# A change to a kernel

A Trainium2 kernel in raw Bass. Each change is traced through the code before it is run; then its result is given, and at the end why.

## The inputs

From the reference program:

~~~python
kernel_name = 'mk_decoder_postln_d2_seqx_r8_5637a0'
~~~

The reference program's inputs, by name, type and shape:

~~~text
x: float32 [32, 64, 128]
ctx_1024: float32 [32, 64, 128]
mask_BxS2_bf1: bool [32, 64]
L0_attn_Wq: float32 [128, 128]
L0_attn_bq: float32 [128]
L0_attn_Wk: float32 [128, 128]
L0_attn_bk: float32 [128]
L0_attn_Wv: float32 [128, 128]
L0_attn_bv: float32 [128]
L0_xattn_Wq: float32 [128, 128]
L0_xattn_bq: float32 [128]
L0_xattn_Wk: float32 [128, 128]
L0_xattn_bk: float32 [128]
L0_xattn_Wv: float32 [128, 128]
L0_xattn_bv: float32 [128]
L0_xattn_Wo: float32 [128, 128]
L0_xattn_bo: float32 [128]
L0_ffn_Wq: float32 [128, 128]
L0_ffn_bq: float32 [128]
L0_ffn_Wk: float32 [128, 128]
L0_ffn_bk: float32 [128]
L0_ffn_Wv: float32 [128, 128]
L0_ffn_bv: float32 [128]
L0_ffn_Wo: float32 [128, 128]
L0_ffn_bo: float32 [128]
L0_ffn_Wg: float32 [128, 8]
L0_ffn_bg: float32 [8]
L0_ffn_W1: float32 [8, 128, 512]
L0_ffn_b1: float32 [8, 512]
L0_ffn_W2: float32 [8, 512, 128]
L0_ffn_b2: float32 [8, 128]
L1_attn_w_qkv: float32 [128, 384]
L1_attn_b_qkv: float32 [384]
L1_attn_w_out: float32 [128, 128]
L1_attn_b_out: float32 [128]
L1_xattn_Wq: float32 [128, 128]
L1_xattn_bq: float32 [128]
L1_xattn_Wk: float32 [128, 128]
L1_xattn_bk: float32 [128]
L1_xattn_Wv: float32 [128, 128]
L1_xattn_bv: float32 [128]
L1_xattn_Wo: float32 [128, 128]
L1_xattn_bo: float32 [128]
L1_xattn_g0: float32 [128]
L1_xattn_b0: float32 [128]
L1_xattn_g1: float32 [128]
L1_xattn_b1: float32 [128]
L1_ffn_router_w: float32 [8, 128]
L1_ffn_w_gate: float32 [8, 256, 128]
L1_ffn_w_up: float32 [8, 256, 128]
L1_ffn_w_down: float32 [8, 128, 256]
~~~

## The kernel

This version passes the check below. Parts that the changes do not touch are left out, as marked.

~~~python
from contextlib import ExitStack
import concourse.bass as bass
from concourse import mybir
F32 = mybir.dt.float32
F16 = mybir.dt.float16
BF16 = mybir.dt.bfloat16
U8 = mybir.dt.uint8
ALU = mybir.AluOpType
ACT = mybir.ActivationFunctionType
AX = mybir.AxisListType.X
P = 128
D = 128
SEQ = 64
BATCH = 32
TOKENS = BATCH * SEQ
CHUNK = 512
TILES = CHUNK // P
SEQS = CHUNK // SEQ
SLOTS = 2
ITERS = TOKENS // (CHUNK * SLOTS)
HEADS = 16
HD = D // HEADS
PAIRS = HEADS // 2
GROUPS = 4
E = 8
D0 = 512 // P
F1 = 256 // P
BANKS = 5
Y_BANKS, PV_BANKS = 2, 1
VRING = 2
H_RING, T_RING = 4, 3
VSTEP = 188
VBACK = 60
VW = 32 + PAIRS * (VSTEP + 1)
EPS = 1e-5
MHA_SCALE = float(HD) ** -0.5
ONE_SCALE = (0.125, float(D) ** -0.5)
MASKED = -1e8
LINKS = 152
W_ONE = {(0, "q"): 0, (0, "k"): 1, (0, "v"): 2, (1, "q"): 3, (1, "k"): 4, (1, "v"): 5, (1, "o"): 6}
W_MHA = {(m, w): 7 + 4 * m + n for m in range(3) for n, w in enumerate("qkvo")}
NPROJ = 19
# ... lines 43 to 49 left out
NW = W_DN1 + E * F1 * D
R_ONE = {(0, "v"): 0, (1, "v"): 1, (1, "o"): 2}
R_MHA = {(m, w): 3 + 2 * m + n for m in range(3) for n, w in enumerate("vo")}
R_G0 = 9 * D
R_B2 = R_G0 + E
NR = R_B2 + D
C_ONE = {(0, "q"): 0, (0, "k"): 1, (1, "q"): 2, (1, "k"): 3}
C_MHA = {(m, w): 4 + 2 * m + n for m in range(3) for n, w in enumerate("qk")}
C_B1 = 10
C_PART = C_B1 + E * D0
NC = C_PART + 2
K_ID, K_PERM, K_CROSS, K_ROPE, K_SIGN = 0, 128, 256, 384, 448
K_IOTA = K_SIGN + 1
K_LN = K_IOTA + E
NK = K_LN + 4 * D
S_SEL, S_ONES, NS = 0, PAIRS * D, PAIRS * D + D
def row_of(h, i):
    p, j = h % 2, h // 2
    return 64 * (j // 4) + 32 * p + 4 * i + j % 4
def vcol_of(h, i):
    return 64 * (h % 2) + 8 * (h // 2) + i
def step(pe, latency):
    return ("step", (pe, latency))
def tr_steps(name, s):
    yield ("bank", ("T", name, s))
    yield ("split", ("T", name, s))
    yield step(0.9, 1.8)
# ... lines 77 to 97 left out
def prepare_steps(m, s):
    if m == 1:
        yield ("bank", ("mk", m, s))
        yield ("split", ("mk", m, s))
    yield ("bank", ("mq", m, s))
    yield ("split", ("mq", m, s))
    yield step(0.7, PREP[m])
# ... lines 105 to 135 left out
def enter_steps(s):
    yield from tr_steps("c", s)
    for m in (0, 2):
        yield ("bank", ("mk", m, s))
        yield ("split", ("mk", m, s))
    yield step(1.3, 1.0)
    yield from tr_steps("x0", s)
    yield from single_steps(0, s)
    yield step(0, 1.3)
    yield from tr_steps("x1", s)
    yield from prepare_steps(0, s)
# ... lines 147 to 192 left out
        yield step(1.7 * (n >= 3), MHA_PAUSE)
def ffn_steps(f, s):
    inner = (D0, F1)[f]
    total = E * inner
    for n in range(total + FLAG):
        i = s * total + n
        if n < total:
            yield ("bank", ("up", f, i))
            if f == 1:
                yield ("bank", ("ga", f, i))
            yield ("ring", ("h", f, i))
        if n >= FLAG and (n - FLAG) % inner == 0:
            yield ("acc", ("y", f, (i - FLAG) // inner))
        yield step(0.65 * (n < total) * (1 + f) + 0.67 * (n >= FLAG), 0)
MHA_PAUSE = 0.8
HEAVY = [("mha", 0), ("ffn", 0), ("mha", 1), ("mha", 2), ("ffn", 1)]
PREP = (9.5, 13.0, 9.5)
SLOW = 1.2
def schedule():
    make = {"mha": mha_steps, "ffn": ffn_steps, "enter": enter_steps, "between": between_steps}
    def steps_of(key):
        found, marks = [], {}
        for kind, x in make[key[0]](*key[1:]):
            if kind == "step":
                found.append(x)
            elif kind == "mark":
                marks[x] = len(found) - 1
        return found, marks
    heavy, chains = [[] for _ in range(SLOTS)], [[] for _ in range(SLOTS)]
    for s in range(SLOTS):
        for k, (kind, number) in enumerate(HEAVY):
            key = (kind, number, s)
            found, _ = steps_of(key)
            if kind == "mha":
                needs = {0: [(k, s, "ready")]}
                gives = {len(found) - 1: ((k, s, "done"), 2.2)}
            else:
                needs = {0: [(k, s, "input")], (D0, F1)[number] + FLAG - 1: [(k, s, "ready")]}
                gives = {len(found) - 1: ((k, s, "done"), 1.4)}
            same = [n for n in range(k) if HEAVY[n][0] == kind]
            if s:
                needs[0].append((k, 0, "done"))
            elif same:
                needs[0].append((same[-1], 1, "done"))
            if k == len(HEAVY) - 1:
                needs[0].append((k - 1, 1, "done"))
            for n, (pe, latency) in enumerate(found):
                heavy[s].append((key, pe, latency, needs.get(n, []), gives.get(n)))
        for k in range(-1, len(HEAVY)):
            key = ("enter", s) if k < 0 else ("between", k, s)
            found, marks = steps_of(key)
            at = {n: mark for mark, n in marks.items()}
            for n, (pe, latency) in enumerate(found):
                latency *= SLOW
                needs = [(k, s, "done")] if n == 0 and k >= 0 else []
                gives = ((k + 1, s, "ready"), latency) if n == len(found) - 1 else (at[n], latency) if n in at else None
                chains[s].append((key, pe, latency, needs, gives))
    order, done, now = [], {}, 0.0
    programs, at, free = [*chains, *heavy], [0] * 4, [0.0] * 4
    while any(at[n] < len(x) for n, x in enumerate(programs)):
        ready = []
        for n, x in enumerate(programs):
            if at[n] < len(x) and all(need in done for need in x[at[n]][3]):
                rank = n if n < SLOTS else n + (SLOTS if x[at[n]][0][0] == "ffn" else 0)
                ready.append((max([free[n]] + [done[need] for need in x[at[n]][3]]), rank, n))
        start = max(now, min(ready)[0])
        n = min((rank, n) for time, rank, n in ready if time <= start)[1]
        key, pe, latency, _, gives = programs[n][at[n]]
        order.append(key)
        now = start + pe
        at[n], free[n] = at[n] + 1, now + latency
        if gives:
            done[gives[0]] = now + gives[1]
    live, plan = {}, []
    for key in order:
        if key not in live:
            live[key] = make[key[0]](*key[1:])
        for x in live[key]:
            if x[0] == "step":
                break
            if x[0] != "mark":
# ... lines 274 to 277 left out
FLAG = 3
class Signal:
    def __init__(self, sem, steps, inc=1, base=0):
        self.sem, self.steps, self.inc, self.base = sem, list(steps), inc, base
        self.at = {x: n for n, x in enumerate(self.steps)}
    def after(self, it, step):
        return it * (len(self.steps) * self.inc) + (self.base + (self.at[step] + 1) * self.inc)
    def before(self, it, step):
        return it * (len(self.steps) * self.inc) + (self.base + self.at[step] * self.inc)
def build(nc, t):
    order, plan = schedule()
# ... lines 289 to 297 left out
    with ctx:
        def sb(name, shape, dt):
            return ctx.enter_context(nc.sbuf_tensor(name, shape, dt))
        def sem(name):
            return ctx.enter_context(nc.semaphore(name))
# ... lines 303 to 311 left out
        half = sb("half", [P, TILES], F32)
        mk_bias = sb("mk_bias", [P, SLOTS, SEQS], F32)
        mk8 = sb("mk8", [P, SLOTS, SEQS], U8)
        seq_any = sb("seq_any", [P, SLOTS, SEQS], F32)
        xs = sb("xs", [P, SLOTS, TILES, D], F32)
        ys = sb("ys", [P, SLOTS, TILES, D], F32)
        os_ = ys[:].rearrange("p s t d -> p s (t d)")
        zs = sb("zs", [P, SLOTS, TILES, D], F32)
        qs = zs[:].rearrange("p s t d -> p s (t d)")
        xt = sb("xt", [P, SLOTS, 2, CHUNK], F16)
        ct = sb("ct", [P, SLOTS, 2, CHUNK], F16)
        qh = sb("qh", [P, SLOTS, 2, CHUNK], F16)
        kh = sb("kh", [P, SLOTS, 2, CHUNK], F16)
        oh = kh
        qstack = sb("qstack", [P, SLOTS, GROUPS, CHUNK], F16)
        kstack = sb("kstack", [P, SLOTS, 2, GROUPS * SEQS, 2, SEQ], F16)
        vm = sb("vm", [P, VRING, 2, 2, VW], F16)
        r32 = {kind: sb(f"r32_{kind}", [P, n, CHUNK], F32) for kind, n in ring_size.items()}
        rhl = {kind: sb(f"rhl_{kind}", [P, n, 2, CHUNK], F16) for kind, n in ring_size.items()}
        rden = sb("rden", [P, 2, 256], F32)
        mx = sb("mx", [P, SLOTS, TILES, HEADS], F32)
        mhl = sb("mhl", [P, 2, P], BF16)
        mt = sb("mt", [P, 2, P], BF16)
        amask = sb("amask", [P, SLOTS, CHUNK], BF16)
        kmask8 = sb("kmask8", [P, SLOTS, CHUNK], U8)
        stats = sb("stats", [P, SLOTS, TILES, 6], F32)
        mv = sb("mv", [P, SLOTS, TILES, 2], F32)
# ... lines 339 to 346 left out
        psum = [ctx.enter_context(nc.psum_tensor(f"bank{i}", [P, CHUNK], F32)) for i in range(BANKS + Y_BANKS + PV_BANKS)]
        kd = [[nc.dram_tensor(f"k_scratch{m}{s}", [P, GROUPS, CHUNK], F16, kind="Internal").ap() for s in range(SLOTS)] for m in range(3)]
        qd = [nc.dram_tensor(f"q_scratch{s}", [P, GROUPS, CHUNK], F16, kind="Internal").ap() for s in range(SLOTS)]
        in_stack = [kstack[:, s].rearrange("p v g u t -> p (v g u t)").bitcast(F32) for s in range(SLOTS)]
        in_ring = [r32["h"][:].rearrange("p r c -> p (r c)"), rhl["h"][:].rearrange("p r k c -> p (r k c)").bitcast(F32)]
        half_att = W_UP0 // 2
        part0, part1 = (W_GA1 - W_UP0) // 4, (NW - W_GA1) // 3
        pieces = [(n * half_att, half_att, in_ring[n][:, 0:half_att]) for n in range(2)]
        pieces += [(W_UP0 + n * part0, part0, in_stack[n // 2][:, n % 2 * part0:(n % 2 + 1) * part0]) for n in range(4)]
        pieces += [(W_GA1 + n * part1, part1, in_ring[n % 2][:, 0:part1]) for n in range(3)]
        ATTENTION_PIECES, MIXTURE0_PIECES, SPLIT_BY_TWO = 2, 6, 7
        biases_f32 = r32["t"][:].rearrange("p r c -> p (r c)")[:, 0:NR]
        consts_f32 = rhl["t"][:].rearrange("p r k c -> p (r k c)").bitcast(F32)[:, 0:NS]
        consts_in = sem("consts_in")
        stage_in = [sem(f"stage_in{i}") for i in range(len(pieces))]
        rot_done, w_hi, w_lo = sem("rot_done"), sem("w_hi"), sem("w_lo")
        small_prep, pool_prep, pool_split = sem("small_prep"), sem("pool_prep"), sem("pool_split")
        dve_link = sem("dve_link")
        pool_cleared = sem("pool_cleared")
        aggr_turn = sem("aggr_turn")
        prep_link = sem("prep_link")
        chunk_in = [Signal(sem(f"chunk_in{s}"), ["in"], 48) for s in range(SLOTS)]
        stored = [Signal(sem(f"stored{s}"), range(1), 16, base=1) for s in range(SLOTS)]
        home, all_read, first = {}, [], 0
        for steps, size in ((banks, BANKS), (ys_, Y_BANKS), (pvs, PV_BANKS)):
            for n in range(size):
                b, mine = first + n, steps[n::size]
                full, read = Signal(sem(f"bank_full{b}"), mine), Signal(sem(f"bank_read{b}"), mine, base=1)
                all_read.append(read)
                home.update({x: (psum[b], full, read) for x in mine})
            first += size
        hi = Signal(sem("split_hi"), splits)
        from_sbuf = [x for x in splits if x[0] in ("p", "mo") or x[:2] in (("q", 0), ("k", 0), ("mk", 0))]
        lo = Signal(sem("split_lo"), from_sbuf)
        r_hi = Signal(sem("hidden_hi"), rings["h"])
        r_lo = {kind: Signal(sem(f"ring_lo_{kind}"), rings[kind]) for kind in "ht"}
        ends = {r: (("pv", r[1], r[2] // 2) if r[0] == "t" else ("y", r[1], r[2] // (D0, F1)[r[1]])) for r in rings["t"] + rings["h"]
                if (r[0] == "t" and r[2] % 2 and r[3]) or (r[0] == "h" and (r[2] + 1) % (D0, F1)[r[1]] == 0)}
        r_used = {kind: Signal(sem(f"ring_used_{kind}"), [r for r in rings[kind] if r not in ends]) for kind in "ht"}
        f32_ready = [Signal(sem(f"f32_ready{s}"), [("mk", 0), ("q", 0), ("k", 0), ("p", 0), ("mo", 0), ("p", 1), ("mo", 1), ("mo", 2)]) for s in range(SLOTS)]
        smax = [Signal(sem(f"softmax_max{s}"), range(2)) for s in range(SLOTS)]
        sexp = [Signal(sem(f"softmax_exp{s}"), range(2)) for s in range(SLOTS)]
        k_stored = [[Signal(sem(f"k_stored{m}{s}"), range(1), 64) for s in range(SLOTS)] for m in range(3)]
        q_stored = [Signal(sem(f"q_stored{s}"), range(3), 64) for s in range(SLOTS)]
        k_in = [Signal(sem(f"k_stacked{s}"), range(3), 64) for s in range(SLOTS)]
        k_back = [Signal(sem(f"k_back{s}"), range(1), 32) for s in range(SLOTS)]
        zs_free = [Signal(sem(f"context_used{s}"), range(1), base=1) for s in range(SLOTS)]
        ctx_in = [Signal(sem(f"ctx_in{s}"), ["in"], 16) for s in range(SLOTS)]
        q_in = [Signal(sem(f"q_stacked{s}"), range(3), 16) for s in range(SLOTS)]
        halves3 = [(m, h) for m in range(3) for h in range(n_tiles // 2)]
        max_split = Signal(sem("max_split"), [(m, i) for m in range(3) for i in range(n_tiles)])
        v_hi = Signal(sem("v_hi"), [(m, i) for m in range(3) for i in range(n_tiles)])
        den_ln = Signal(sem("den_ln"), halves3)
        den_done = Signal(sem("den_reciprocal"), halves3)
        variance = [Signal(sem(f"variance{s}"), lns) for s in range(SLOTS)]
        rstd_done = [Signal(sem(f"rstd{s}"), lns) for s in range(SLOTS)]
        normed = [Signal(sem(f"normalised{s}"), lns[:2] + ["x1"] + lns[2:]) for s in range(SLOTS)]
        masks_ready = [Signal(sem(f"masks_ready{s}"), range(1)) for s in range(SLOTS)]
        gate_in = [Signal(sem(f"gate_shifted{s}"), range(2)) for s in range(SLOTS)]
        gate_exp = [Signal(sem(f"gate_exp{s}"), range(2)) for s in range(SLOTS)]
        gate_stack = [Signal(sem(f"gate_stack{s}"), range(1)) for s in range(SLOTS)]
        block = ctx.enter_context(nc.Block())
        def full_of(name):
            return home[name][1]
        def read_of(name):
            return home[name][2]
        def full_sem(name):
            return full_of(name).sem
        def full_value(it, name):
            return full_of(name).after(it, name)
        def read_sem(name):
            return read_of(name).sem
        def read_value(it, name):
            return read_of(name).after(it, name)
        def free_sem(name):
            return read_of(name).sem
        def free_value(it, name):
            return read_of(name).before(it, name)
        def split_sem(name):
            return lo.sem if name in lo.at else read_sem(name)
        def split_value(it, name):
            return lo.after(it, name) if name in lo.at else read_value(it, name)
        def used_sem(r):
            return full_sem(ends[r]) if r in ends else r_used[r[0]].sem
        def used_value(it, r):
            return full_value(it, ends[r]) if r in ends else r_used[r[0]].after(it, r)
        def place(r):
            return r_lo[r[0]].at[r] % ring_size[r[0]]
        def stood_there(r):
            n = r_lo[r[0]].at[r] - ring_size[r[0]]
            return rings[r[0]][n] if n >= 0 else None
        def link_value(it):
            links[0] += 1
            return it * LINKS + links[0]
        def bank_of(name):
            return home[name][0]
        def run(it, programs):
            live = {}
            for key in order:
                if key not in live:
                    live[key] = programs[key[0]](it, *key[1:])
                next(live[key])
            for program in live.values():
                assert next(program, "ended") == "ended"
        def flat(buf, s):
            return buf[:, s].rearrange("p t d -> p (t d)")
        def tiled(ap, n=TILES):
            return ap.rearrange("p (t d) -> p t d", t=n)
        def spread(ap, n):
            return ap.unsqueeze(2).broadcast_to([ap.shape[0], ap.shape[1], n])
        def repeat(ap, n):
            return ap.unsqueeze(1).broadcast_to([ap.shape[0], n, ap.shape[1]])
        def v_dst(i, k, p):
            return vm[64 * p:64 * p + 64, i % VRING, k, :, 32 * p:32 * p + PAIRS * (VSTEP + 1)].rearrange(
                "q s (j w) -> q s j w", j=PAIRS)[:, :, :, 0:4 * HD:4]
        def v_src(name, p):
            return bank_of(name)[64 * p:64 * p + 64, 0:128].rearrange("q (s j i) -> q s j i", s=2, i=HD)
        single_dst = {"v": qstack, "q": qh, "k": kh, "p": kh, "o": oh}
        @block.sync
        def _(sp):
            for n in range(ATTENTION_PIECES):
                o, c, staged = pieces[n]
                sp.dma_start(staged, t["weights"][:, o:o + c]).then_inc(stage_in[n], 16)
            sp.dma_start(kc[:], t["consts"]).then_inc(consts_in, 16)
            sp.dma_start(cb[:], t["col_bias"]).then_inc(consts_in, 16)
            sp.dma_start(consts_f32, t["consts16"]).then_inc(consts_in, 16)
            sp.dma_start(biases_f32, t["row_bias"]).then_inc(consts_in, 16)
            for s in range(SLOTS):
                sp.sem_inc(zs_free[s].sem, 1)
                sp.sem_inc(stored[s].sem, 1)
            with sp.Fori(0, ITERS) as it:
                for s in range(SLOTS):
                    base = it * (SLOTS * CHUNK) + s * CHUNK
                    sp.wait_ge(zs_free[s].sem, zs_free[s].before(it, 0))
                    sp.dma_start(zs[:, s], t["ctx"][bass.ds(base, CHUNK), :].rearrange("(t p) d -> p t d", p=P)).then_inc(ctx_in[s].sem, 16)
                for s in range(SLOTS):
                    base = it * (SLOTS * CHUNK) + s * CHUNK
                    sp.wait_ge(stored[s].sem, stored[s].before(it, 0))
                    sp.dma_start(kmask8[:, s], t["mask_row"][:, bass.ds(base, CHUNK)].broadcast_to([P, CHUNK])).then_inc(chunk_in[s].sem, 16)
                    sp.dma_start(mk8[:, s], t["mask_cols"][:, bass.ds(it * (SLOTS * SEQS) + s * SEQS, SEQS)]).then_inc(chunk_in[s].sem, 16)
                    sp.dma_start(xs[:, s], t["x"][bass.ds(base, CHUNK), :].rearrange("(t p) d -> p t d", p=P)).then_inc(chunk_in[s].sem, 16)
                def by_parts(scratch):
                    return scratch.rearrange("(ui a b) g t -> a b ui g t", a=2, b=2)
                def store_k(m, src, s):
                    for a in range(2):
                        for b in range(2):
                            sp.dma_start(by_parts(kd[m][s])[a, b], src[:, s, a]).then_inc(k_stored[m][s].sem, 16)
                def store_q(s):
                    for b in range(2):
                        for a in range(2):
                            sp.dma_start(by_parts(qd[s])[a, b], qh[:, s, b]).then_inc(q_stored[s].sem, 16)
                def stack_k(m, s):
                    for u in range(4):
                        sp.dma_start(kstack[32 * u:32 * u + 32, s, u // 2, :, u % 2, :],
                                     kd[m][s][32 * u:32 * u + 32].rearrange("r g (s k) -> r (g s) k", k=SEQ)).then_inc(k_in[s].sem, 16)
                def stack_q(s):
                    sp.dma_start(qstack[:, s], qd[s]).then_inc(q_in[s].sem, 16)
# ... lines 504 to 533 left out
        def _(pe):
            mm = nc.tensor.matmul
            def prod3(out, left, right, first=True, last=True, check=False):
                mm(out, left(0), right(0), start=first, stop=False, skip_group_check=check)
                mm(out, left(0), right(1), start=False, stop=False, skip_group_check=check)
                return mm(out, left(1), right(0), start=False, stop=last, skip_group_check=check)
            def weight(col, n=D):
                return lambda k: w[:, k, col:col + n]
            def cols(buf, s, a, n):
                return lambda k: buf[:, s, k, a:a + n]
            def transposed(it, name, src, eye=K_ID):
                pe.wait_ge(free_sem(name), free_value(it, name))
                o = bank_of(name)
                for i in range(TILES):
                    last = nc.tensor.transpose(o[:, i * P:(i + 1) * P], src[:, i, :], kc[:, eye:eye + P])
                last.then_inc(full_sem(name), 1)
            def token_major(it, name, src, s, col, bias, n=D):
                pe.wait_ge(free_sem(name), free_value(it, name))
                o = bank_of(name)
                for i in range(TILES):
                    out = o[:, i * n:(i + 1) * n]
                    last = prod3(out, cols(src, s, i * P, P), weight(col, n), last=bias is None)
                    if bias is not None:
                        last = mm(out, ones_rows[:], rb[:, bias:bias + n], start=False, stop=True)
                last.then_inc(full_sem(name), 1)
            def feature_major(it, name, col, src, s):
                pe.wait_ge(free_sem(name), free_value(it, name))
                prod3(bank_of(name)[:], weight(col), lambda k: src[:, s, k]).then_inc(full_sem(name), 1)
            def input_t(it, name, src, after, s):
                pe.wait_ge(normed[s].sem, normed[s].after(it, after))
                transposed(it, ("T", name, s), src[:, s])
                yield
            def single(it, a, tname, s):
                pe.wait_ge(split_sem(("T", tname, s)), split_value(it, ("T", tname, s)))
                for x in "qk":
                    feature_major(it, (x, a, s), W_ONE[a, x] * D, xt, s)
                token_major(it, ("v", a, s), xt, s, W_ONE[a, "v"] * D, R_ONE[a, "v"] * D)
                yield
                pe.wait_ge(split_sem(("k", a, s)), split_value(it, ("k", a, s)))
                pe.wait_ge(free_sem(("s", a, s)), free_value(it, ("s", a, s)))
                o = bank_of(("s", a, s))
                for i in range(TILES):
                    last = prod3(o[:, i * P:(i + 1) * P], cols(qh, s, i * P, P), cols(kh, s, i * P, P))
                last.then_inc(full_sem(("s", a, s)), 1)
                yield
                yield
                yield
                pe.wait_ge(split_sem(("p", a, s)), split_value(it, ("p", a, s)))
                pe.wait_ge(free_sem(("pt", a, s)), free_value(it, ("pt", a, s)))
                o = bank_of(("pt", a, s))[:].bitcast(F16)
                for k in range(2):
                    for i in range(TILES):
                        c = k * CHUNK + i * P
                        last = nc.tensor.transpose(o[:, c:c + P], kh[:, s, k, i * P:(i + 1) * P], ident16[:])
                last.then_inc(full_sem(("pt", a, s)), 1)
                yield
                pe.wait_ge(read_sem(("pt", a, s)), read_value(it, ("pt", a, s)))
                pe.wait_ge(free_sem(("o", a, s)), free_value(it, ("o", a, s)))
                o = bank_of(("o", a, s))
                for i in range(TILES):
                    v, pt = cols(qstack, s, i * P, P), cols(qh, s, i * P, P)
                    last = prod3(o[:, i * P:(i + 1) * P], *((v, pt) if a else (pt, v)))
                last.then_inc(full_sem(("o", a, s)), 1)
                if a:
                    yield
                    pe.wait_ge(split_sem(("o", a, s)), split_value(it, ("o", a, s)))
                    token_major(it, ("wo", a, s), oh, s, W_ONE[a, "o"] * D, R_ONE[a, "o"] * D)
                yield
            def prepare(it, m, tname, s):
                pe.wait_ge(split_sem(("T", tname, s)), split_value(it, ("T", tname, s)))
                if m == 1:
                    feature_major(it, ("mk", m, s), W_MHA[m, "k"] * D, xt, s)
                feature_major(it, ("mq", m, s), W_MHA[m, "q"] * D, xt, s)
                yield
# ... lines 608 to 621 left out
            def make_gates(it, f, tname, s):
# ... lines 623 to 640 left out
                yield
            def mha(it, m, s):
                src_kv = xt if m == 1 else ct
                def values_of(i):
# ... lines 645 to 658 left out
                def scores(i):
# ... lines 660 to 665 left out
                    for hb in range(2):
                        pe.wait_ge(free_sem(("n", m, i, hb)), free_value(it, ("n", m, i, hb)))
                        o = bank_of(("n", m, i, hb))
                        for gi in range(2):
                            for b in range(2):
                                c0 = (i % TILES) * P + b * SEQ
                                g = 2 * hb + gi
                                keys = kstack[:, s, :, g * SEQS + c0 // SEQ].rearrange("p v u k -> p v (u k)")
                                out = o[b * SEQ:(b + 1) * SEQ, gi * 256:(gi + 1) * 256]
                                last = mm(out, qstack[:, s, g, c0:c0 + SEQ], keys, start=True, stop=m > 0)
# ... lines 676 to 678 left out
                def maxima_t(i):
                    pe.wait_ge(max_split.sem, max_split.after(it, (m, i)))
                    pe.wait_ge(free_sem(("mt", m, i)), free_value(it, ("mt", m, i)))
                    o = bank_of(("mt", m, i))[:].bitcast(BF16)
                    nc.tensor.transpose(o[:, 0:P], mhl[:, i % 2, :], identb[:]).then_inc(full_sem(("mt", m, i)), 1)
                def scores_t(i, b):
# ... lines 685 to 690 left out
                    for j in range(PAIRS):
                        vp, g = j // 4, j % 4
                        out = o[:, j * SEQ:(j + 1) * SEQ]
                        mm(out, kstack[:, s, vp, g * SEQS + c0 // SEQ].rearrange("p u k -> p (u k)"), qstack[:, s, g, c0:c0 + SEQ], start=True, stop=False)
                        last = mm(out, negsel[:, j, :], mt[:, i % 2, b * SEQ:(b + 1) * SEQ], start=False, stop=True)
                    last.then_inc(full_sem(("t", m, i, b)), 1)
# ... lines 697 to 721 left out
                for n in range(TILES + 3):
# ... lines 723 to 739 left out
                    yield
            def ffn(it, f, s):
                inner = (D0, F1)[f]
                total = E * inner
# ... lines 744 to 770 left out
            def enter(it, s):
                pe.wait_ge(ctx_in[s].sem, ctx_in[s].after(it, "in"))
                transposed(it, ("T", "c", s), zs[:, s])
                yield
                pe.wait_ge(split_sem(("T", "c", s)), split_value(it, ("T", "c", s)))
                for m in (0, 2):
                    feature_major(it, ("mk", m, s), W_MHA[m, "k"] * D, ct, s)
                yield
                pe.wait_ge(chunk_in[s].sem, chunk_in[s].after(it, "in"))
                transposed(it, ("T", "x0", s), xs[:, s])
                yield
                yield from single(it, 0, "x0", s)
                yield
                yield from input_t(it, "x1", xs, "l0", s)
                yield from prepare(it, 0, "x1", s)
# ... lines 786 to 810 left out
            with pe.Fori(0, ITERS) as it:
                run(it, {"enter": enter, "between": between, "mha": mha, "ffn": ffn})
        @block.scalar
        def _(act):
            go = nc.scalar.activation
            def split_hi(it, name, dst, bias=None, f32=None):
                if f32 is None:
                    act.wait_ge(full_sem(name), full_value(it, name))
                    f32 = bank_of(name)[:]
                if bias is None:
                    go(dst, f32, ACT.Copy).then_inc(hi.sem, 1)
                else:
                    go(dst, f32, ACT.Identity, bias=cb[:, bias:bias + 1]).then_inc(hi.sem, 1)
            def transposed_hi(it, name, dst, s):
                split_hi(it, ("T", name, s), dst[:, s, 0])
                yield
            def single(it, a, s):
                split_hi(it, ("v", a, s), qstack[:, s, 0])
                for x, dst, f32 in (("q", qh, qs), ("k", kh, os_)):
                    if a == 0:
                        act.wait_ge(f32_ready[s].sem, f32_ready[s].after(it, (x, 0)))
                        stacked = k_stored[2 if x == "q" else 0][s]
                        act.wait_ge(stacked.sem, stacked.after(it, 0))
                        split_hi(it, (x, a, s), dst[:, s, 0], f32=f32[:, s])
                    else:
                        split_hi(it, (x, a, s), dst[:, s, 0], bias=C_ONE[a, x])
                yield
                act.wait_ge(smax[s].sem, smax[s].after(it, a))
                for i in range(TILES):
                    tile = os_[:, s, i * P:(i + 1) * P]
                    last = go(tile, tile, ACT.Exp, bias=sm[:, s, 1, i:i + 1], scale=ONE_SCALE[a], accum_out=sm[:, s, 2, i:i + 1])
                last.then_inc(sexp[s].sem, 1)
                yield
                act.wait_ge(f32_ready[s].sem, f32_ready[s].after(it, ("p", a)))
                split_hi(it, ("p", a, s), kh[:, s, 0], f32=os_[:, s])
                yield
                yield
                name = ("pt", a, s)
                act.wait_ge(full_sem(name), full_value(it, name))
                go(qh[:, s].rearrange("p k t -> p (k t)"), bank_of(name)[:].bitcast(F16), ACT.Copy).then_inc(read_sem(name), 1)
                yield
                if a:
                    split_hi(it, ("o", a, s), oh[:, s, 0])
                    yield
                yield
            def prepare(it, m, s):
                if m == 1:
                    split_hi(it, ("mk", m, s), kh[:, s, 0], bias=C_MHA[m, "k"])
                if m == 2:
                    act.wait_ge(full_sem(("mq", m, s)), full_value(it, ("mq", m, s)))
                    c = C_MHA[m, "q"]
                    go(qs[:, s], bank_of(("mq", m, s))[:], ACT.Identity, bias=cb[:, c:c + 1])
                split_hi(it, ("mq", m, s), qh[:, s, 0], bias=C_MHA[m, "q"])
                yield
# ... lines 865 to 883 left out
            def make_gates(it, f, s):
# ... lines 885 to 891 left out
                if f == 0:
                    name = ("gt", s)
                    act.wait_ge(full_sem(name), full_value(it, name))
                    go(gtr[:, s], bank_of(name)[:].bitcast(F16)[:, 0:CHUNK], ACT.Copy).then_inc(read_sem(name), 1)
                    yield
                yield
            def mha(it, m, s):
                def place_v(i):
                    name = ("mv", m, i)
                    act.wait_ge(full_sem(name), full_value(it, name))
                    old = (m, i - VRING) if i >= VRING else (m - 1, n_tiles + i - VRING)
                    if old[0] >= 0:
                        act.wait_ge(used_sem(("t", *old, 1)), used_value(it, ("t", *old, 1)))
                    for p in range(2):
                        last = go(v_dst(i, 0, p), v_src(name, p), ACT.Copy)
                    last.then_inc(v_hi.sem, 1)
                for n in range(TILES + 3):
# ... lines 909 to 944 left out
                    yield
            def ffn(it, f, s):
                total = E * (D0, F1)[f]
                for n in range(total + FLAG):
# ... lines 949 to 968 left out
            def enter(it, s):
                yield from transposed_hi(it, "c", ct, s)
                act.wait_ge(f32_ready[s].sem, f32_ready[s].after(it, ("mk", 0)))
                split_hi(it, ("mk", 0, s), kh[:, s, 0], f32=qs[:, s])
                split_hi(it, ("mk", 2, s), qh[:, s, 0], bias=C_MHA[2, "k"])
                yield
                yield from transposed_hi(it, "x0", xt, s)
                yield from single(it, 0, s)
                yield
                yield from transposed_hi(it, "x1", xt, s)
                yield from prepare(it, 0, s)
            def between(it, k, s):
# ... lines 981 to 999 left out
                else:
                    yield
                    base = it * (SLOTS * CHUNK) + s * CHUNK
                    act.wait_ge(normed[s].sem, normed[s].after(it, "l5"))
                    act.dma_start(t["out"][bass.ds(base, CHUNK), :].rearrange("(t p) d -> p t d", p=P), xs[:, s]).then_inc(stored[s].sem, 16)
                    yield
            for n, (o, c, staged) in enumerate(pieces[:SPLIT_BY_TWO]):
# ... lines 1007 to 1011 left out
            with act.Fori(0, ITERS) as it:
                nc.scalar.preload_act_table_set(EXP_LN)
                run(it, {"enter": enter, "between": between, "mha": mha, "ffn": ffn})
        @block.vector
        def _(dve):
            v = nc.vector
            def split_lo(it, name, dst, bias=None, f32=None):
                dve.wait_ge(hi.sem, hi.after(it, name))
                if f32 is not None:
                    v.tensor_tensor(dst[:, 1], f32, dst[:, 0], ALU.subtract).then_inc(lo.sem, 1)
                elif bias is None:
                    v.tensor_tensor(dst[:, 1], bank_of(name)[:], dst[:, 0], ALU.subtract).then_inc(read_sem(name), 1)
                else:
                    v.scalar_tensor_tensor(dst[:, 1], bank_of(name)[:], cb[:, bias:bias + 1], dst[:, 0], ALU.add, ALU.subtract).then_inc(read_sem(name), 1)
            def transposed_lo(it, name, dst, s):
                split_lo(it, ("T", name, s), dst[:, s])
                yield
            def norm_stats(it, name, s, src):
                for i in range(TILES):
                    last = v.bn_stats(stats[:, s, i, :], src[:, s, i, :])
                last.then_inc(dve_link, 1)
                dve.wait_ge(dve_link, link_value(it))
                dve.sem_inc(aggr_turn, 1)
                for i in range(TILES):
                    last = v.bn_aggr(mv[:, s, i, :], stats[:, s, i, :])
                last.then_inc(dve_link, 1)
                dve.wait_ge(dve_link, link_value(it))
                v.tensor_scalar(ve[:, s, :], mv[:, s, :, 1], EPS, None, ALU.add).then_inc(variance[s].sem, 1)
            def norm_apply(it, name, s, src, dst, affine=None):
                dve.wait_ge(rstd_done[s].sem, rstd_done[s].after(it, name))
                for i in range(TILES):
                    last = v.tensor_scalar(dst[:, s, i, :], src[:, s, i, :], mv[:, s, i, 0:1], rstd[:, s, i:i + 1], ALU.subtract, ALU.mult)
                if affine is not None:
                    c = K_LN + affine * D
                    last.then_inc(dve_link, 1)
                    dve.wait_ge(dve_link, link_value(it))
                    v.tensor_tensor(dst[:, s], dst[:, s], repeat(kc[:, c:c + D], TILES), ALU.mult).then_inc(dve_link, 1)
                    dve.wait_ge(dve_link, link_value(it))
                    last = v.tensor_tensor(dst[:, s], dst[:, s], repeat(kc[:, c + D:c + 2 * D], TILES), ALU.add)
                last.then_inc(normed[s].sem, 1)
            def residual_norm(it, name, step, s):
                step = (*step, s)
                dve.wait_ge(full_sem(step), full_value(it, step))
                v.tensor_tensor(flat(ys, s), bank_of(step)[:], flat(xs, s), ALU.add).then_inc(read_sem(step), 1)
                dve.wait_ge(read_sem(step), read_value(it, step))
                norm_stats(it, name, s, ys)
                yield
                norm_apply(it, name, s, ys, xs)
                yield
            def single(it, a, s):
                if a == 0:
                    for x, dst in (("q", qs), ("k", os_)):
                        dve.wait_ge(full_sem((x, 0, s)), full_value(it, (x, 0, s)))
                        c = C_ONE[0, x]
                        v.scalar_tensor_tensor(tiled(dst[:, s], SEQS), tiled(bank_of((x, 0, s))[:], SEQS), cb[:, c:c + 1],
                                               repeat(kc[:, K_ROPE:K_ROPE + SEQ], SEQS), ALU.add, ALU.mult).then_inc(read_sem((x, 0, s)), 1)
                        dve.wait_ge(read_sem((x, 0, s)), read_value(it, (x, 0, s)))
                        dve.sem_inc(f32_ready[s].sem, 1)
                split_lo(it, ("v", a, s), qstack[:, s])
                for x, dst, f32 in (("q", qh, qs), ("k", kh, os_)):
                    if a == 0:
                        split_lo(it, (x, a, s), dst[:, s], f32=f32[:, s])
                    else:
                        split_lo(it, (x, a, s), dst[:, s], bias=C_ONE[a, x])
                yield
                name = ("s", a, s)
                dve.wait_ge(full_sem(name), full_value(it, name))
                if a == 0:
                    dve.wait_ge(split_sem(("k", a, s)), split_value(it, ("k", a, s)))
                v.tensor_tensor(tiled(os_[:, s]), tiled(bank_of(name)[:]), repeat(kc[:, K_CROSS:K_CROSS + P], TILES), ALU.add).then_inc(read_sem(name), 1)
                dve.wait_ge(read_sem(name), read_value(it, name))
                v.reduce_max(sm[:, s, 0, :], tiled(os_[:, s]), AX).then_inc(dve_link, 1)
                dve.wait_ge(dve_link, link_value(it))
                v.tensor_scalar(sm[:, s, 1, :], sm[:, s, 0, :], -ONE_SCALE[a], None, ALU.mult).then_inc(smax[s].sem, 1)
                yield
                dve.wait_ge(sexp[s].sem, sexp[s].after(it, a))
                v.reciprocal(sm[:, s, 3, :], sm[:, s, 2, :]).then_inc(dve_link, 1)
                dve.wait_ge(dve_link, link_value(it))
                v.tensor_tensor(tiled(os_[:, s]), tiled(os_[:, s]), spread(sm[:, s, 3, :], P), ALU.mult).then_inc(f32_ready[s].sem, 1)
                yield
                split_lo(it, ("p", a, s), kh[:, s], f32=os_[:, s])
                yield
                yield
                if a == 0:
                    yield from residual_norm(it, "l0", ("o", 0), s)
                else:
                    split_lo(it, ("o", a, s), oh[:, s])
                    yield
                    name = ("wo", a, s)
                    dve.wait_ge(full_sem(name), full_value(it, name))
                    v.tensor_tensor(flat(zs, s), bank_of(name)[:], flat(xs, s), ALU.add).then_inc(read_sem(name), 1)
                    dve.wait_ge(read_sem(name), read_value(it, name))
                    dve.sem_inc(normed[s].sem, 1)
                    yield
            def masks(it, s):
                dve.wait_ge(chunk_in[s].sem, chunk_in[s].after(it, "in"))
                v.tensor_copy(os_[:, s], kmask8[:, s]).then_inc(dve_link, 1)
                dve.wait_ge(dve_link, link_value(it))
                v.reduce_max(seq_any[:, s], tiled(os_[:, s], SEQS), AX).then_inc(dve_link, 1)
                dve.wait_ge(dve_link, link_value(it))
                v.tensor_tensor(tiled(os_[:, s], SEQS), tiled(os_[:, s], SEQS), spread(seq_any[:, s], SEQ), ALU.subtract).then_inc(dve_link, 1)
                dve.wait_ge(dve_link, link_value(it))
                v.tensor_scalar(amask[:, s], os_[:, s], -MASKED / MHA_SCALE, None, ALU.mult)
                v.tensor_tensor(mk_bias[:, s], mk8[:, s], seq_any[:, s], ALU.subtract).then_inc(dve_link, 1)
                dve.wait_ge(dve_link, link_value(it))
                v.tensor_scalar(mk_bias[:, s], mk_bias[:, s], -MASKED, None, ALU.mult).then_inc(masks_ready[s].sem, 1)
            def context_keys(it, s):
                name = ("mk", 0, s)
                dve.wait_ge(full_sem(name), full_value(it, name))
                c = C_MHA[0, "k"]
                v.scalar_tensor_tensor(qs[:, s], bank_of(name)[:], cb[:, c:c + 1], kmask8[:, s], ALU.add, ALU.mult).then_inc(read_sem(name), 1)
                dve.wait_ge(read_sem(name), read_value(it, name))
                dve.sem_inc(f32_ready[s].sem, 1)
                split_lo(it, name, kh[:, s], f32=qs[:, s])
                split_lo(it, ("mk", 2, s), qh[:, s], bias=C_MHA[2, "k"])
                yield
            def prepare(it, m, s):
                if m == 1:
                    split_lo(it, ("mk", m, s), kh[:, s], bias=C_MHA[m, "k"])
                split_lo(it, ("mq", m, s), qh[:, s], bias=C_MHA[m, "q"])
                yield
            def leave(it, m, s):
                if m < 2:
                    split_lo(it, ("mo", m, s), oh[:, s], f32=os_[:, s])
                    yield
                    yield from residual_norm(it, ("l1", "l3")[m], ("mw", m), s)
# ... lines 1138 to 1159 left out
                yield
            def mha(it, m, s):
                def place_v(i):
                    name = ("mv", m, i)
                    dve.wait_ge(v_hi.sem, v_hi.after(it, (m, i)))
                    for p in range(2):
                        last = v.tensor_tensor(v_dst(i, 1, p), v_src(name, p), v_dst(i, 0, p), ALU.subtract)
                    last.then_inc(read_sem(name), 1)
# ... lines 1168 to 1237 left out
            def gates_top2(it, s):
# ... lines 1239 to 1244 left out
                def first_of(vals, top, c, onehot):
                    tt(onehot, vals, spread(top, E), ALU.is_equal).then_inc(dve_link, 1)
                    dve.wait_ge(dve_link, link_value(it))
                    stt(tmp, onehot, -float(E), iota, ALU.mult, ALU.add).then_inc(dve_link, 1)
                    dve.wait_ge(dve_link, link_value(it))
                    v.tensor_reduce(c, tmp, AX, ALU.min).then_inc(dve_link, 1)
                    dve.wait_ge(dve_link, link_value(it))
                    tt(onehot, tmp, spread(c, E), ALU.is_equal).then_inc(dve_link, 1)
                    dve.wait_ge(dve_link, link_value(it))
                def within(top, t_, keep):
                    tt(tmp, ab, spread(top, E), ALU.max).then_inc(dve_link, 1)
                    dve.wait_ge(dve_link, link_value(it))
                    stt(keep, tmp, 0.02, t_, ALU.mult, ALU.is_ge).then_inc(dve_link, 1)
                    dve.wait_ge(dve_link, link_value(it))
# ... lines 1259 to 1298 left out
                yield
            def ffn(it, f, s):
                inner = (D0, F1)[f]
                total = E * inner
# ... lines 1303 to 1311 left out
                            v.tensor_copy(rhl["h"][:, place(r), 0, :], f32).then_inc(r_hi.sem, 1)
                        else:
                            dve.wait_ge(read_sem(("ga", f, i)), read_value(it, ("ga", f, i)))
                            dve.wait_ge(full_sem(("up", f, i)), full_value(it, ("up", f, i)))
                            v.tensor_tensor(f32, bank_of(("up", f, i))[:], f32, ALU.mult).then_inc(read_sem(("up", f, i)), 1)
                    if n >= FLAG and (n - FLAG) % inner == inner - 1:
                        e = (n - FLAG) // inner
                        name = ("y", f, s * E + e)
                        dve.wait_ge(full_sem(name), full_value(it, name))
                        src = xs if f and e == 0 else ys
                        for ti in range(TILES):
                            last = v.scalar_tensor_tensor(ys[:, s, ti, :], bank_of(name)[:, ti * P:(ti + 1) * P], gates[:, s, ti, e:e + 1],
                                                          src[:, s, ti, :], ALU.mult, ALU.add)
                        last.then_inc(read_sem(name), 1)
                        dve.wait_ge(read_sem(name), read_value(it, name))
                    yield
            def enter(it, s):
                masks(it, s)
                yield from transposed_lo(it, "c", ct, s)
                yield from context_keys(it, s)
                yield from transposed_lo(it, "x0", xt, s)
                yield from single(it, 0, s)
                yield from transposed_lo(it, "x1", xt, s)
                yield from prepare(it, 0, s)
            def between(it, k, s):
                if k == 0:
                    yield from leave(it, 0, s)
                    yield from transposed_lo(it, "x2", xt, s)
                    yield from single(it, 1, s)
                    yield from transposed_lo(it, "x3", xt, s)
                    yield from gates_dense(it, s)
                elif k == 1:
                    norm_stats(it, "l2", s, ys)
                    yield
                    norm_apply(it, "l2", s, ys, xs)
                    yield
                    yield from transposed_lo(it, "x4", xt, s)
                    yield from prepare(it, 1, s)
# ... lines 1350 to 1366 left out
            def after(ins):
                prep_count[0] += 1
                ins.then_inc(prep_link, 1)
                dve.wait_ge(prep_link, prep_count[0])
# ... lines 1371 to 1395 left out
            with dve.Fori(0, ITERS) as it:
                links[0] = 0
                run(it, {"enter": enter, "between": between, "mha": mha, "ffn": ffn})
            assert links[0] == LINKS, links[0]
        @block.gpsimd
        def _(pool):
            g = nc.gpsimd
            def norm(it, name, s):
                pool.wait_ge(variance[s].sem, variance[s].after(it, name))
                g.tensor_tensor(rstd[:, s, :], ve[:, s, :], half[:], ALU.pow).then_inc(rstd_done[s].sem, 1)
                yield
            def idle(steps):
                for _ in range(steps):
                    yield
            def part_lo(it, r):
                ri = place(r)
                if r[0] == "t":
                    pool.wait_ge(read_sem(r), read_value(it, r))
                else:
                    pool.wait_ge(r_hi.sem, r_hi.after(it, r))
                g.tensor_tensor(rhl[r[0]][:, ri, 1, :], r32[r[0]][:, ri, :], rhl[r[0]][:, ri, 0, :], ALU.subtract).then_inc(r_lo[r[0]].sem, 1)
            def mha(it, m, s):
                for n in range(TILES + 3):
                    yield
                    yield
                    for b in range(2):
                        if 2 <= n < TILES + 2:
                            part_lo(it, ("t", m, s * TILES + n - 2, b))
                        yield
                    yield
            def ffn(it, f, s):
                total = E * (D0, F1)[f]
                for n in range(total + FLAG):
                    i = s * total + n
                    if f == 0 and n < total:
                        part_lo(it, ("h", f, i))
                    if f == 1 and 1 <= n <= total:
                        part_lo(it, ("h", f, i - 1))
                    yield
            def enter(it, s):
                yield from idle(8)
                yield from norm(it, "l0", s)
                yield from idle(3)
# ... lines 1439 to 1476 left out
            def load_piece(n):
                o, c, staged = pieces[n]
                pool.dma_start(staged, t["weights"][:, o:o + c]).then_inc(stage_in[n], 16)
            def split_piece(n):
                o, c, staged = pieces[n]
                pool.wait_ge(stage_in[n], 16)
                g.tensor_copy(w[:, 0, o:o + c], staged).then_inc(pool_split, 1)
                pool.wait_ge(pool_split, 2 * (n - SPLIT_BY_TWO) + 1)
                g.tensor_tensor(w[:, 1, o:o + c], staged, w[:, 0, o:o + c], ALU.subtract).then_inc(pool_split, 1)
# ... lines 1486 to 1494 left out
            with pool.Fori(0, ITERS) as it:
                run(it, {"enter": enter, "between": between, "mha": mha, "ffn": ffn})
EXP_LN = "natural_log_exp_and_others"
def _arrays(inp):
# ... lines 1499 to 1556 left out
    return {
        "x": f["x"].reshape(TOKENS, D), "ctx": f["ctx_1024"].reshape(TOKENS, D),
        "mask_row": mask.reshape(1, TOKENS), "mask_cols": np.concatenate([mask.T, mask.T], axis=0),
        "weights": weights, "row_bias": row_bias, "col_bias": col_bias, "consts": k, "consts16": k16,
    }
def kernel(**inputs):
# ... lines 1563 to 1567 left out
    for name, a in _arrays(inputs).items():
        a = _np.ascontiguousarray(a)
        arrays["in_" + name] = a
        t[name] = nc.dram_tensor("in_" + name, a.shape, mybir.dt.from_np(a.dtype), kind="ExternalInput").ap()
    t["out"] = nc.dram_tensor("out", (TOKENS, D), F32, kind="ExternalOutput").ap()
# ... lines 1573 to 1576 left out
~~~

## The check

Each version is built for the chip and then run in the instruction-level simulator with its race detector on. The run must end, and the outputs must be finite and agree with the reference within bounds. A version can fail by a data race, a semaphore race, a deadlock, NaN or inf, wrong values, a read of memory that it has not written, or a refusal by the build. The simulator fills memory that was never written with NaN and refuses most reads of bytes that still belong to an earlier tile. The race detector takes semaphore waits and drains, with what follows from them, as order. Queue order serves between TensorE's matmuls and transposes, except in the row-tile case below; on another engine it does not order a compute instruction's write after an earlier compute instruction's read, whatever the distance. It also counts as data races, when nothing orders them, two engines on one PSUM bank and 32-partition quadrant, reads included; two matmuls from different row tiles of one tiling mode into one bank and quadrant; and two Pool instructions in which different Q7 cores both read or both write the same 16 partitions, the cores being counted from each operand's start partition. A wait on an engine's compute instruction covers its earlier compute instructions. Most reads of SBUF or PSUM bytes last written under another tensor's name are refused, padding included.

## Change 1, to the kernel above

~~~diff
--- before.py
+++ after.py
@@ -207,7 +207,8 @@
 MHA_PAUSE = 0.8
 HEAVY = [("mha", 0), ("ffn", 0), ("mha", 1), ("mha", 2), ("ffn", 1)]
 PREP = (9.5, 13.0, 9.5)
-SLOW = 1.2
+SLOW = (1.2, 1.2, 1.2, 1.2, 1.2, 1.2)
+HEAVY_RANK = {("mha", 0): (0, 1), ("ffn", 0): (4, 5), ("mha", 1): (0, 1), ("mha", 2): (0, 1), ("ffn", 1): (4, 5)}
 def schedule():
     make = {"mha": mha_steps, "ffn": ffn_steps, "enter": enter_steps, "between": between_steps}
     def steps_of(key):
@@ -243,7 +244,7 @@
             found, marks = steps_of(key)
             at = {n: mark for mark, n in marks.items()}
             for n, (pe, latency) in enumerate(found):
-                latency *= SLOW
+                latency *= SLOW[k + 1]
                 needs = [(k, s, "done")] if n == 0 and k >= 0 else []
                 gives = ((k + 1, s, "ready"), latency) if n == len(found) - 1 else (at[n], latency) if n in at else None
                 chains[s].append((key, pe, latency, needs, gives))
@@ -253,7 +254,7 @@
         ready = []
         for n, x in enumerate(programs):
             if at[n] < len(x) and all(need in done for need in x[at[n]][3]):
-                rank = n if n < SLOTS else n + (SLOTS if x[at[n]][0][0] == "ffn" else 0)
+                rank = n - 9 if n < SLOTS else HEAVY_RANK[x[at[n]][0][:2]][n - SLOTS]
                 ready.append((max([free[n]] + [done[need] for need in x[at[n]][3]]), rank, n))
         start = max(now, min(ready)[0])
         n = min((rank, n) for time, rank, n in ready if time <= start)[1]
@@ -1326,9 +1327,9 @@
                         dve.wait_ge(read_sem(name), read_value(it, name))
                     yield
             def enter(it, s):
-                masks(it, s)
                 yield from transposed_lo(it, "c", ct, s)
                 yield from context_keys(it, s)
+                masks(it, s)
                 yield from transposed_lo(it, "x0", xt, s)
                 yield from single(it, 0, s)
                 yield from transposed_lo(it, "x1", xt, s)
~~~

### Trace

1. The diff by hunk.
 - `SLOW` becomes a six-entry tuple and `HEAVY_RANK` is added. Both are host-side schedule numbers.
 - `latency *= SLOW[k + 1]` indexes that tuple.
 - `rank` is formed differently for chains and heavy programs.
 - In the VectorE `enter`, `masks(it, s)` moves from the front to after `context_keys`. It touches `kmask8`, `mk8`, `os_`, `seq_any`, `amask`, `mk_bias`, `chunk_in`, `dve_link` and `masks_ready`.

2. Can `SLOW[k + 1]` run out of range or change a number? The loop is `for k in range(-1, len(HEAVY))`, with `HEAVY` of length 5, so k is -1..4 and the index 0..5. There are six entries, all 1.2. Every latency keeps its value.

3. Does the new rank reorder anything? `programs = [*chains, *heavy]`, so n = 0,1 are chains and 2,3 are heavy. Old ranks: chains 0,1; mha 2,3; ffn 4,5. New ranks: chains -9,-8; mha 0,1; ffn 4,5. The key `x[at[n]][0][:2]` is (kind, number), which names all five entries. The ranks keep the same strict order chains < mha < ffn, and slot 0 before slot 1. Selection uses only comparisons of rank after time, so `order` and `plan` come out the same. Bank homes and semaphore counts derived from the plan stay put.

4. Does the move disturb the `dve_link` count? The wait values come from `link_value` at call time, counting in emission order. `masks` makes four increments and four calls, in pairs, wherever it stands. The total still meets `assert links[0] == LINKS`. `masks` has no yield, so it now runs in the step of `T x0`, after the final `yield` of `context_keys`. The number of yields in `enter` is unchanged.

5. Could the moved `masks` block others? It waits for `chunk_in[s]`, 48 per trip, from three DMAs whose only printed gate is `stored[s]`. On trip 0 the preamble's `sp.sem_inc(stored[s].sem, 1)` satisfies that. On later trips the previous trip's output store does. PE waits for the same `chunk_in` before the `x0` transpose, so no cycle is added.

6. Does `os_` clash at its new time? `masks` writes and reads `os_[:, s]` through `dve_link` waits. The next printed user is `single`, on the same engine, which overwrites `os_` for k after a wait on full `("k", 0, s)` and after the last link wait. The `amask` write without its own increment precedes the `mk_bias` write, whose link is waited on. That closes the scratch side.

7. Who orders the bytes of `kmask8` before their first VectorE read? The writer is `sp.dma_start(kmask8[:, s], ...).then_inc(chunk_in[s].sem, 16)`. The first reader is now `context_keys`: `v.scalar_tensor_tensor(qs[:, s], bank_of(name)[:], cb[:, c:c + 1], kmask8[:, s], ...)`. Before the change, `masks` ran ahead with `dve.wait_ge(chunk_in[s].sem, chunk_in[s].after(it, "in"))`, value 48 on trip 0. That wait went away from the front of `enter` along with the block.

8. Does another wait bring `chunk_in` in? `context_keys` waits for `full_sem(("mk", 0, s))`, from PE. PE in `enter` first waits for `ctx_in[s]`, transposes `zs`, waits for the split of `T c`, runs the two `mk` products, and only then does `pe.wait_ge(chunk_in[s].sem, ...)` before `T x0`. So the full count of `mk` carries `ctx_in` only. The `T c` split on ScalarE and VectorE waits for that PE output and for `hi`, neither touching `chunk_in`. For slot 1, `chunk_in[1]` is a separate semaphore with the same pattern.

9. Does `ctx_in` cover the mask load by queue order? The SP queue issues both ctx loads first and the `kmask8` loads after them. The Trainium skill's DMA page says completion is not FIFO per issuing engine and that the semaphore is what shows data has landed; here the mask load is even the later one. Nothing orders it before the read.

10. On trip 0, does the read find unwritten bytes? The weights must be staged and split before the `mk` product, which leaves the small mask load time to land. A read of unwritten bytes is possible but unlikely. On trip 1 the same gap exists: `after(1, "in")` = 96 is waited on only afterwards. The lack of order holds on every schedule.

11. Weighing: the schedule hunks are neutral, and the count and scratch checks close. The certain fault is the DMA write of `kmask8` against the VectorE read in `context_keys`. The forecast is that the race detector reports it as a data race; stale or unwritten data would depend on timing.

Verdict before the run: it fails with a data race (chance of passing: 3 in 100).

### Result

The version failed with a data race.

~~~text
RaceCondition: Single-core race (core 0)
READ(kmask8) without proper synchronization with prior op WRITE(kmask8) that updates chunk_in0 to 16, but this READ only waited on chunk_in0 >= 0. The prior op is SDMA packets on HWDGE queue of SP (qSPDynamicHW) engines 0,1,2,3,4,5,6,7,8,9,10,11,12,13,14,15 (#8 on engine 0).
Prior Instruction I-90 :  SP DMACopy wait:S[stored0]>=R[SP_tmp_87] out=[dt.uint8@kmask8_set:[[1024, 128], [1, 512]], R64[SP_bcreg0_lo:SP_bcreg0_hi]] in=[dt.uint8@in_mask_row_set:R[SP_tmp_70][[0, 128], [1, 512]], R64[SP_bcreg0_lo:SP_bcreg0_hi]] queue=qSPDynamicHW mode=Copy oob_is_err=True cce_op=AluOpType.bypass single_packet=False ant_dge_precooked=True  update:S[chunk_in0]+=16
Current Instruction I-8151 : DVE TensorScalarPtr wait:S[bank_full2]>=R[DVE_tmp_8148] out=[dt.float32@zs_set:[[1024, 128], [1, 512]]] in=[dt.float32@bank2_set:[[512, 128], [1, 512]], dt.float32@cb_set+5:[[44, 128], [1, 1]], dt.uint8@kmask8_set:[[1024, 128], [1, 512]]] op0=AluOpType.add reverse0=False op1=AluOpType.mult reverse1=False apply_transpose=False is_tensor_scalar_addr=False is_scalar_tensor_tensor=True is_tensor_tensor_scan=False negate_second_output=False  update:S[bank_read2]++1
~~~

## Trying a fix

Step 7 found it: `kmask8` is written by the SP copy that takes `chunk_in0` to 16, and read by the DVE instruction in `context_keys` after waiting only for `bank_full2`. One repair is to wait for the full 48 before that read; waiting there leaves `masks` moved.

~~~diff
--- before.py
+++ after.py
@@ -1118,4 +1118,5 @@
                 v.tensor_scalar(mk_bias[:, s], mk_bias[:, s], -MASKED, None, ALU.mult).then_inc(masks_ready[s].sem, 1)
             def context_keys(it, s):
+                dve.wait_ge(chunk_in[s].sem, chunk_in[s].after(it, "in"))
                 name = ("mk", 0, s)
                 dve.wait_ge(full_sem(name), full_value(it, name))
~~~

The full count of all three chunk loads now precedes the `kmask8` read for both slots and every trip. No increment, link count or yield changes. SP gates the loads only on the previous trip's store, so no cycle appears. The remaining risk is a left-out reader of `amask` or `mk_bias` that relied on the early `masks` instead of `masks_ready`, or an order that the first `chunk_in` wait gave the `T c` split. Both look unlikely. Chance of passing: 88 in 100.

The patched version passed the check.

The run confirms that the added `chunk_in[s]` wait closes the race and that no other fault shows; the patched version was not run on a chip. It cures the fault and keeps `masks` moved, but the read also waits for `mk8` and `xs`, which it does not use, since one semaphore counts all three loads; it did so before the change too. "waiting only for `bank_full2`" is too narrow: `hi` was waited on for `T c`. "only on the previous trip's store" is false: `zs_free` waits precede the loads on SP. The added wait still makes no new cycle: before the change VectorE made the same wait even earlier, ahead of the `T c` split.

## Why change 1 failed

The rule comes from the Trainium skill's DMA page: only the full semaphore count shows that a load has landed. Before the change, the `chunk_in[s]` wait at the head of `masks` ran first in VectorE's `enter` and so protected every later `kmask8` read, the one in `context_keys` included. A chip could read a mask not yet landed or the previous trip's (not run).

The trace in hindsight. The cause was reached. Steps 7 and 8 decided it: they follow the lost wait and find that the full count of `mk` does not bring `chunk_in` to VectorE.

Step 5 is false in "whose only printed gate is `stored[s]`": on the same SP queue the waits on `zs_free[0]` and `zs_free[1]` stand before those DMAs too, and slot 1's also stand behind `stored[0]`. Trip 0 still passes, since the preamble increments both.

Step 10's "leaves the small mask load time to land" is a guess about timing, and the PE waits on split weights are left out; the result names only missing order. Its 96 is right (48 + 48). The repeated numbers of steps 2 to 4 recount correctly: six entries, ranks -9 and -8, four increments.

To carry over. When a block that holds a semaphore wait moves later on its engine, list every access that it used to precede and that needs what the wait covered, such as a read of the loaded bytes, and check that another wait, direct or through another engine, still orders each one.
